# A change to a kernel

A Trainium2 kernel in raw Bass. Each change is traced through the code before it is run; then its result is given, and at the end why.

## The inputs

From the reference program:

~~~python
kernel_name = 'mk_lm_tower_d2_tok_ids2048_r4_48239a'
~~~

The reference program's inputs, by name, type and shape:

~~~text
x: int32 [8, 256]
L0_tok_Wq: float32 [4, 512, 128]
L0_tok_Wk: float32 [4, 512, 128]
L0_attn_Wr: float32 [2048, 512]
L0_attn_Wk: float32 [2048, 512]
L0_attn_Wv: float32 [2048, 512]
L0_attn_Wo: float32 [512, 2048]
L0_attn_time_decay: float32 [16, 128]
L0_attn_time_first: float32 [16, 128]
L0_attn_time_mix_k: float32 [1, 1, 512]
L0_attn_time_mix_v: float32 [1, 1, 512]
L0_attn_time_mix_r: float32 [1, 1, 512]
L0_ffn_w1: float32 [2048, 512]
L0_ffn_b1: float32 [2048]
L0_ffn_w2: float32 [512, 2048]
L0_ffn_b2: float32 [512]
L1_attn_Wq: float32 [512, 2048]
L1_attn_Wk: float32 [512, 2048]
L1_attn_Wv: float32 [512, 2048]
L1_attn_Wo: float32 [2048, 512]
L1_ffn_lut: float32 [16]
L1_ffn_gate_idx: int32 [1376, 512]
L1_ffn_up_idx: int32 [1376, 512]
L1_ffn_down_idx: int32 [512, 1376]
~~~

## The kernel

This version passes the check below. Parts that the changes do not touch are left out, as marked.

~~~python
from contextlib import ExitStack
import concourse.bass as bass
from concourse import mybir
ALU = mybir.AluOpType
ACT = mybir.ActivationFunctionType
AX = mybir.AxisListType
F32 = mybir.dt.float32
F16 = mybir.dt.float16
BF16 = mybir.dt.bfloat16
I32 = mybir.dt.int32
I16 = mybir.dt.int16
P = 128
B, S, D = 8, 256, 512
KT = D // P
NTOK = B * S
NT = NTOK // P
CH = 512
NC = NTOK // CH
TPC = CH // P
# ... lines 20 to 23 left out
PW = 2048
# ... lines 25 to 53 left out
PASSES = ((0, 0), (0, 1), (1, 0))
def build(nc, a):
    with ExitStack() as ctx:
        def sb(name, shape, dt):
            return ctx.enter_context(nc.sbuf_tensor(name, shape, dt))
        def sem(name):
            return ctx.enter_context(nc.semaphore(name))
# ... lines 61 to 77 left out
        rsum = sb("rsum", [P, 4], F32)
        rinv = sb("rinv", [P, 4], F32)
        work = sb("work", [P, WORK], F32)
        ps = ctx.enter_context(nc.psum_tensor("ps", [P, 8, 512], F32))
        dec_dram = a["glu_dec"]
        rw16 = nc.dram_tensor("rw16", (P, RW_PIECES, 2 * PW), F16, kind="Internal").ap()
# ... lines 84 to 87 left out
        def act_T(plane):
            return planes[:, plane, :].rearrange("p (k t) -> p k t", k=KT)
        tokT = [act_T(0), act_T(1)]
        def encR(half_, tt):
            at = (tt % TPC) * NTOK + (tt // TPC) * CH
            return planes[:, 2 + half_, at:at + D]
# ... lines 94 to 96 left out
        prob = w32(1024, 768)
        pT = [w16(1792 + i * 384, 768) for i in range(2)]
# ... lines 99 to 103 left out
        stg_full = [sem(f"stg_full{i}") for i in range(2)]
        consts_in, rest_in, b2_in = (sem(x) for x in (
            "consts_in", "rest_in", "b2_in"))
        w_ready, tw_hi, pet_in = (sem(x) for x in (
            "w_ready", "tw_hi", "pet_in"))
        setup_done, abs_done, wsum_ps, scale_done, b2_added = (sem(x) for x in (
            "setup_done", "abs_done", "wsum_ps", "scale_done", "b2_added"))
        dve_chain, act_chain, pool_chain, dec_chain = (sem(x) for x in (
# ... lines 112 to 121 stand in the diff
            "scored", "masked", "row_max", "exps", "inv_sum", "probs"))
        pT_ps, pT_hi, pT_split = (sem(x) for x in (
            "pT_ps", "pT_hi", "pT_split"))
        prob_hi, prob_lo, pT_in = (sem(x) for x in (
            "prob_hi", "prob_lo", "pT_in"))
        to_ps, to_free = (sem(x) for x in (
            "to_ps", "to_free"))
        cols_in = sem("cols_in")
        ln_stat, ln_rstd, ln_x_ready, ln_T, ln_hi, ln_done = (sem(x) for x in (
            "ln_stat", "ln_rstd", "ln_x_ready", "ln_T", "ln_hi", "ln_done"))
        mix_tmp, mix_y, mix_hi, mix_lo = (sem(x) for x in (
            "mix_tmp", "mix_y", "mix_hi", "mix_lo"))
        r_ps, k2_ps, v_ps = (sem(x) for x in (
            "r_ps", "k2_ps", "v_ps"))
        r_sb, k_sb, kv_sb, scan_done, s_sb, o32_sb, o_hi, o_lo = (sem(x) for x in (
            "r_sb", "k_sb", "kv_sb", "scan_done", "s_sb", "o32_sb", "o_hi", "o_lo"))
        rw_hi, rw_lo, rw_out, rw_acc = (sem(x) for x in (
            "rw_hi", "rw_lo", "rw_out", "rw_acc"))
        rw_stored = [sem(f"rw_stored{i}") for i in range(2)]
        rw32_in = [sem(f"rw32_in{i}") for i in range(2)]
        rw_in = [sem(f"rw_in{i}") for i in range(4)]
        wo_ps, wo_acc = (sem(x) for x in (
            "wo_ps", "wo_acc"))
        idx_in, dec_out = (sem(x) for x in (
            "idx_in", "dec_out"))
        gidx_in, gdec_mask, gdec_leaf, gdec_done = (sem(x) for x in (
            "gidx_in", "gdec_mask", "gdec_leaf", "gdec_done"))
        gsplit, gfree = (sem(x) for x in (
            "gsplit", "gfree"))
        h_ps, g32, g_hi, g_lo, ff_out, ff_bank, ff_acc = (sem(x) for x in (
            "h_ps", "g32", "g_hi", "g_lo", "ff_out", "ff_bank", "ff_acc"))
        mv_ps, mv_hi, mv_lo, mo_ps, mo_hi, mo_lo, mw_ps, mw_acc = (sem(x) for x in (
            "mv_ps", "mv_hi", "mv_lo", "mo_ps", "mo_hi", "mo_lo", "mw_ps", "mw_acc"))
        ga_ps, up_ps, silu_sb, prod_sb, gl_hi, gl_lo = (sem(x) for x in (
            "ga_ps", "up_ps", "silu_sb", "prod_sb", "gl_hi", "gl_lo"))
        out_sem, tick = (sem(x) for x in (
            "out_sem", "tick"))
        te, ve, se, ge = nc.tensor, nc.vector, nc.scalar, nc.gpsimd
# ... lines 160 to 170 left out
        def pe_project(u, bank, done, w, x, between=None):
            for kt in range(KT):
                if kt == 1 and between is not None:
                    between()
                for n, (i, j) in enumerate(PASSES):
                    mm = te.matmul(ps[:, bank, :], w(i, kt), x(j, kt), start=(kt == 0 and n == 0),
                                   stop=(kt == KT - 1 and n == 2))
            mm.then_inc(done, 1)
        def pe_scores(pe, u):
            pe.wait_ge(q_split, u + 1)
            pe.wait_ge(k_split, u + 1)
            for b in range(2):
                t0 = b * S
                first = ps[:, 2, b * P:b * P + P]
                second = ps[:, 3, b * S:b * S + S]
                for n, (i, j) in enumerate(PASSES):
                    te.matmul(first, qs[i][:, t0:t0 + P], ks[j][:, t0:t0 + P], start=(n == 0), stop=(n == 2))
                for n, (i, j) in enumerate(PASSES):
                    mm = te.matmul(second, qs[i][:, t0 + P:t0 + S], ks[j][:, t0:t0 + S], start=(n == 0), stop=(n == 2))
            mm.then_inc(scored, 1)
        def pe_transpose_probs(pe, u):
            pe.wait_ge(probs, u + 1)
            for b in range(2):
                for i in range(3):
                    at = b * 384 + i * P
                    mm = te.transpose(ps[:, 4 + b, i * P:i * P + P], prob[:, at:at + P], ident[:, :])
            mm.then_inc(pT_ps, 1)
        def act_q(act, u):
            act.wait_ge(q_ps, u + 1)
            se.activation(qs[0], ps[:, 0, :], ACT.Copy, scale=SCALE).then_inc(q_hi, 1)
        def act_k(act, u):
            act.wait_ge(k_ps, u + 1)
            se.activation(ks[0], ps[:, 1, :], ACT.Copy).then_inc(k_hi, 1)
        def dve_q(dve, u):
            dve.wait_ge(q_hi, u + 1)
            ve.scalar_tensor_tensor(qs[1], ps[:, 0, :], SCALE, qs[0], ALU.mult, ALU.subtract).then_inc(q_split, 1)
        def dve_k(dve, u):
            dve.wait_ge(k_hi, u + 1)
            ve.tensor_tensor(ks[1], ps[:, 1, :], ks[0], ALU.subtract).then_inc(k_split, 1)
        def dve_max(dve, u):
            dve.wait_ge(scored, u + 1)
            mask = causal.rearrange("p (b k) -> p b k", b=1).to_broadcast([P, 2, P])
            for x in (ps[:, 2, 0:S].rearrange("p (b k) -> p b k", b=2), ps[:, 3, :].rearrange("p (b k) -> p b k", b=2)[:, :, P:S]):
                ins = ve.tensor_tensor(x, x, mask, ALU.add)
            ins.then_inc(masked, 1)
            dve.wait_ge(masked, u + 1)
            ve.tensor_reduce(nmax[:, 0:2], ps[:, 2, 0:S].rearrange("p (b k) -> p b k", b=2), AX.X, ALU.max, negate=True)
            ve.tensor_reduce(nmax[:, 2:4], ps[:, 3, :].rearrange("p (b k) -> p b k", b=2), AX.X, ALU.max, negate=True).then_inc(row_max, 1)
        def act_exp(act, u):
            act.wait_ge(row_max, u + 1)
            for b in range(2):
                x = ps[:, 2, b * P:b * P + P]
                se.activation(x, x, ACT.Exp, bias=nmax[:, b:b + 1], accum_out=rsum[:, b:b + 1])
                x = ps[:, 3, b * S:b * S + S]
                last = se.activation(x, x, ACT.Exp, bias=nmax[:, 2 + b:3 + b], accum_out=rsum[:, 2 + b:3 + b])
            last.then_inc(exps, 1)
        def dve_norm(dve, u):
            dve.wait_ge(exps, u + 1)
            ve.reciprocal(rinv[:, :], rsum[:, :]).then_inc(inv_sum, 1)
            dve.wait_ge(inv_sum, u + 1)
            out = prob.rearrange("p (b k) -> p b k", b=2)
            w = rinv.rearrange("p (i b) -> p i b", i=2)
            ve.tensor_tensor(out[:, :, 0:P], ps[:, 2, 0:S].rearrange("p (b k) -> p b k", b=2),
                             w[:, 0, :].rearrange("p (b k) -> p b k", k=1).to_broadcast([P, 2, P]), ALU.mult)
            ve.tensor_tensor(out[:, :, P:384], ps[:, 3, :].rearrange("p (b k) -> p b k", b=2),
                             w[:, 1, :].rearrange("p (b k) -> p b k", k=1).to_broadcast([P, 2, S]), ALU.mult).then_inc(probs, 1)
        def dve_norm16(dve, u):
# ... lines 238 to 240 left out
            dve.wait_ge(exps, u + 1)
            ve.reciprocal(rinv[:, :], rsum[:, :]).then_inc(inv_sum, 1)
            dve.wait_ge(inv_sum, u + 1)
            out = prob16[0].rearrange("p (b k) -> p b k", b=2)
            w = rinv.rearrange("p (i b) -> p i b", i=2)
            ve.tensor_tensor(out[:, :, 0:P], ps[:, 2, 0:S].rearrange("p (b k) -> p b k", b=2),
                             w[:, 0, :].rearrange("p (b k) -> p b k", k=1).to_broadcast([P, 2, P]), ALU.mult)
            ve.tensor_tensor(out[:, :, P:384], ps[:, 3, :].rearrange("p (b k) -> p b k", b=2),
                             w[:, 1, :].rearrange("p (b k) -> p b k", k=1).to_broadcast([P, 2, S]), ALU.mult).then_inc(prob_hi, 1)
            dve.wait_ge(prob_hi, n + 1)
            for b in range(2):
                at = b * 384
                ve.scalar_tensor_tensor(prob16[1][:, at:at + P], ps[:, 2, b * P:b * P + P], rinv[:, b:b + 1],
                                        prob16[0][:, at:at + P], ALU.mult, ALU.subtract)
                ins = ve.scalar_tensor_tensor(prob16[1][:, at + P:at + 384], ps[:, 3, b * S:b * S + S], rinv[:, 2 + b:3 + b],
                                              prob16[0][:, at + P:at + 384], ALU.mult, ALU.subtract)
            ins.then_inc(prob_lo, 1)
        def sp_pT(sp, n):
            sp.wait_ge(prob_lo, n + 1)
            if n > 0:
                sp.wait_ge(mo_ps, n)
# ... lines 262 to 271 stand in the diff
        def nth(l, c, layers):
            return sum(x in layers for x, _ in TOK[:TOK.index((l, c)) + 1])
        OUT_AT = [TOK.index((LAYERS - 1, c)) + 1 for c in range(NC)]
        def outs_before(u):
            return TPC * sum(x < u for x in OUT_AT)
        LN_UNIT = OUT_AT[0] + 2
# ... lines 278 to 283 stand in the diff
            return act_T(4 + half_)[:, 2 * b + 1, c * CH:c * CH + 384]
        def ew_tile(l, half_, tt):
            at = l % 2 * 8192 + tt * 512 + half_ * 256
            return h16[:, at:at + 256]
        def ew_pair(l, half_, c, b):
            at = l % 2 * 8192 + (c * TPC + 2 * b) * 512
            return h16[:, at:at + 1024].rearrange("p (t i d) -> p t i d", t=2, i=2)[:, :, half_, :]
        h16 = h_flat.bitcast(F16)
        def tok_project0(pe, u, c, q, bank, done):
# ... lines 293 to 295 left out
            pe_project(u, bank, done, lambda i, kt: TOK_W[:, i, 0, q, kt, :], lambda j, kt: tokT[j][:, kt, c * CH:c * CH + CH])
        def tok_project(pe, u):
            l, c = TOK[u]
            if u > OUT_AT[0]:
                pe.wait_ge(to_free, outs_before(u - 1))
            if l == 0:
                tok_project0(pe, u, c, 0, 0, q_ps)
# ... lines 303 to 309 stand in the diff
            for q, done in ((0, q_ps), (1, k_ps)):
                for b in range(2):
                    for n, (i, j) in enumerate(PASSES):
                        te.matmul(ps[:, q, b * S:b * S + S], ew_tile(l, i, c * TPC + 2 * b)[:, q * P:q * P + P],
                                  p_cols(j, c, b)[:, 0:S], start=(n == 0), stop=False)
                    for n, (i, j) in enumerate(PASSES):
                        mm = te.matmul(ps[:, q, b * S + P:b * S + S], ew_tile(l, i, c * TPC + 2 * b + 1)[:, q * P:q * P + P],
                                       p_cols(j, c, b)[:, S:384], start=False, stop=(n == 2))
                mm.then_inc(done, 1)
        def ew_bank(u, b):
            return 7 if b == 1 else 6 if u == 0 or TOK[u - 1][0] == 0 else 2
        def tok_ew(pe, u, b):
            l, c = TOK[u]
            k = nth(l, c, (0, 1, 2)) - 1
            if b == 0:
                pe.wait_ge(enc_lo, KT * (c + 1))
                pe.wait_ge(w_ready, l + 2)
                if ew_bank(u, 0) == 2:
                    pe.wait_ge(probs, u + 1)
# ... lines 329 to 336 stand in the diff
                pe.wait_ge(ew_lo, 2 * k - 1 + b)
            for z in range(2):
                tt = c * TPC + 2 * b + z
                for kt in range(KT):
                    for n, (i, j) in enumerate(PASSES):
                        mm = te.matmul(ps[:, ew_bank(u, b), z * S:z * S + S].rearrange("p (q d) -> p q d", q=2),
                                       tokT[j][:, kt, tt * P:tt * P + P], TOK_W[:, i, l + 1, :, kt, :],
                                       start=(kt == 0 and n == 0), stop=(kt == KT - 1 and n == 2))
# ... lines 345 to 355 stand in the diff
                    te.matmul(at[:, 0:S], p_rows(x, c, b)[:, 0:P], pT[y][:, t0:t0 + S], start=(n == 0), stop=False)
                for n, (x, y) in enumerate(PASSES):
                    te.matmul(at[:, P:S], p_rows(x, c, b)[:, P:S], pT[y][:, t0 + S:t0 + 384], start=False, stop=(n == 2))
# ... lines 359 to 378 stand in the diff
            u = OUT_AT[c]
            if c == 0:
                pe.wait_ge(row_lo, NT)
# ... lines 382 to 388 stand in the diff
                b, late = i // 2, i % 2
                if c < 2 and n == 2:
                    pe.wait_ge(probs, u + 1)
                if c < 2 and n == 3:
# ... lines 393 to 396 left out
                terms = [(k0, P if late else 0)] + ([(k0 + 1, S)] if late else [])
                for z, (kk, at) in enumerate(terms):
                    for m, (x, y) in enumerate(PASSES):
                        mm = te.matmul(ps[:, TO_BANK[c][n], :], p_cols(y, c, b)[:, at:at + P], encR(x, kk),
# ... lines 401 to 421 left out
        def ln_dve_chunk(dve, f, c, chain):
            for j in range(TPC):
                ins = ve.bn_stats(stat[:, j, :], h[:, c * TPC + j, :])
            chain(ins)
            ln_dve_rstd(dve, f, c, chain)
        def ln_dve_rstd(dve, f, c, chain):
            for j in range(TPC):
                ins = ve.bn_aggr(mv[:, c * TPC + j, :], stat[:, j, :])
            chain(ins)
# ... lines 431 to 435 left out
        def ln_dve_x(dve, f, c, j):
# ... lines 437 to 442 left out
            ve.tensor_scalar(ln_x(e), h[:, tt, :].rearrange("p (k t) -> p k t", k=2), mv[:, tt, 0:1], rstd[:, tt:tt + 1], ALU.subtract,
                             ALU.mult).then_inc(ln_x_ready, 1)
        def ln_pe(pe, f, c, j):
            e = 16 * f + 4 * c + j
            pe.wait_ge(ln_x_ready, e + 1)
            if 4 <= e <= 44 or 48 <= e < 57:
                pe.wait_ge(ln_done, e)
            elif 2 <= e < 4 or e >= 57:
                pe.wait_ge(ln_done, e - 1)
            for kt in range(KT):
                mm = te.transpose(ln_bank(e)[:, kt * P:kt * P + P], ln_x(e)[:, kt // 2, kt % 2 * P:kt % 2 * P + P], ident[:, :])
            mm.then_inc(ln_T, 1)
        def ln_act(act, f, c, j):
# ... lines 456 to 458 left out
            src = ln_bank(e).rearrange("p (k t) -> p k t", k=KT)
            se.activation(tokT[0][:, :, tt * P:tt * P + P], src, ACT.Copy).then_inc(ln_hi, 1)
        def ln_dve_lo(dve, f, c, j):
# ... lines 462 to 464 left out
            src = ln_bank(e).rearrange("p (k t) -> p k t", k=KT)
            ve.tensor_tensor(tokT[1][:, :, tt * P:tt * P + P], src, tokT[0][:, :, tt * P:tt * P + P],
                             ALU.subtract).then_inc(ln_done, 1)
# ... lines 468 to 475 left out
        def out_tile(pe, n, bank, pairs, banks=2):
            pe.wait_ge(wo_acc, n + 3 - banks)
            for m, (x, y) in enumerate(pairs):
                mm = te.matmul(ps[:, bank, :], x, y, start=(m == 0), stop=(m == len(pairs) - 1))
# ... lines 480 to 483 left out
        mix = [[act_T(2 * i), act_T(2 * i + 1)] for i in range(3)]
# ... lines 485 to 544 left out
        def rw_pe_proj(pe, c, n):
# ... lines 546 to 551 left out
            for what, done, free in ((0, r_ps, r_sb), (1, k2_ps, k_sb), (2, v_ps, kv_sb)):
# ... lines 553 to 558 left out
                mm.then_inc(done, 1)
# ... lines 560 to 579 left out
        def rw_act(act, c, n):
# ... lines 581 to 584 left out
            se.activation(r_buf, ps[:, 0, :], ACT.Sigmoid).then_inc(r_sb, 1)
# ... lines 586 to 588 left out
            se.activation(k_buf, ps[:, 1, :], ACT.Copy).then_inc(k_sb, 1)
# ... lines 590 to 592 left out
            se.activation(oT[t % 4][0], o_buf, ACT.Copy).then_inc(o_hi, 1)
# ... lines 594 to 603 left out
        def rw_dve(dve, c, n):
# ... lines 605 to 607 left out
            ve.tensor_tensor(kv_buf[:, :, 1:257], k_buf.rearrange("p (b t) -> p b t", b=2),
                             ps[:, 2, :].rearrange("p (b t) -> p b t", b=2), ALU.mult).then_inc(kv_sb, 1)
# ... lines 610 to 613 left out
            for b in range(2):
                ins = ve.tensor_tensor_scan(s_buf[:, b, 1:257], w, kv_buf[:, b, 1:257], 0.0, ALU.mult, ALU.add)
            ins.then_inc(scan_done, 1)
# ... lines 617 to 619 left out
            ve.scalar_tensor_tensor(o_buf.rearrange("p (b t) -> p b t", b=2), kv_buf[:, :, 1:257], par[:, C_FIRST + n:C_FIRST + n + 1],
                                    s_buf[:, :, 0:256], ALU.mult, ALU.add).then_inc(s_sb, 1)
            dve.wait_ge(s_sb, t + 1)
            dve.wait_ge(r_sb, t + 1)
            ve.tensor_tensor(o_buf, o_buf, r_buf, ALU.mult).then_inc(o32_sb, 1)
        def rw_dve_lo(dve, t):
            dve.wait_ge(o_hi, t + 1)
            ve.tensor_tensor(oT[t % 4][1], o_buf, oT[t % 4][0], ALU.subtract).then_inc(o_lo, 1)
# ... lines 628 to 663 left out
        def dec_block(dve, i):
            k = [0]
            def done(ins, apart=False):
                k[0] += 1
                ins.then_inc(dec_chain, 1)
# ... lines 669 to 688 left out
            for b, n in ((0, 4), (1, 2), (2, 1)):
                pairs = dec_v[:, 0:8:8 // (2 * n), :].rearrange("p (n two) c -> p n two c", two=2)
                mask = dec_m[b].rearrange("p (n c) -> p n c", n=1).to_broadcast([P, n, DEC])
                ins = ve.copy_predicated(pairs[:, :, 0, :], mask, pairs[:, :, 1, :])
# ... lines 693 to 696 left out
            ins.then_inc(dec_chain, 1)
# ... lines 698 to 719 left out
        def gdec_dve_leaves(dve, b):
# ... lines 721 to 723 left out
            for j, v in reversed(list(enumerate(gdec_slots(b)))):
                if j == 0 and b >= 2:
                    dve.wait_ge(gfree, b - 1)
                ins = ve.tensor_scalar(v.bitcast(I32), idx, lutx[:, j:j + 1], lut[:, 2 * j:2 * j + 1], ALU.bitwise_and, ALU.bitwise_xor)
            ins.then_inc(gdec_leaf, 1)
# ... lines 729 to 736 left out
        def gdec_pool_split(pool, b):
# ... lines 738 to 741 left out
            ge.tensor_scalar(hi, x, 1.0, 0.0, ALU.mult, ALU.add).then_inc(gsplit, 1)
            pool.wait_ge(gsplit, b + 1)
            ge.tensor_tensor(lo, x, hi, ALU.subtract).then_inc(gfree, 1)
        def split(pool, k, before, dst, nth, n=PW):
            wait_apart(pool, stg_full[k], 16 + before * 16)
            for x in range(0, n, CH):
                ins = ge.tensor_scalar(dst[0][:, x:x + CH], stg[:, k, x:x + CH], 1.0, 0.0, ALU.mult, ALU.add)
            ins.then_inc(pool_chain, 1)
            pool.wait_ge(pool_chain, nth + 1)
            for x in range(0, n, CH):
                ins = ge.tensor_tensor(dst[1][:, x:x + CH], stg[:, k, x:x + CH], dst[0][:, x:x + CH], ALU.subtract)
            ins.then_inc(w_ready, 1)
# ... lines 754 to 758 left out
        def ff_pe_proj(pe, t):
# ... lines 760 to 764 left out
            if k == 0:
                pe.wait_ge(ln_done, 16 + 4 * (c + 1))
# ... lines 767 to 794 left out
        def ff_act(act, t):
# ... lines 796 to 800 left out
            se.activation(f32_buf[t % 2], ps[:, t % 3, :], ACT.Gelu, bias=par[:, C_B1 + t % HEADS:C_B1 + t % HEADS + 1]).then_inc(g32, 1)
# ... lines 802 to 804 left out
            se.activation(gT[t % FF_BUF][0], f32_buf[t % 2], ACT.Copy).then_inc(g_hi, 1)
        def ff_dve(dve, t):
            dve.wait_ge(g_hi, t + 1)
            ve.tensor_tensor(gT[t % FF_BUF][1], f32_buf[t % 2], gT[t % FF_BUF][0], ALU.subtract).then_inc(g_lo, 1)
# ... lines 809 to 827 left out
        def ff_pe(pe):
# ... lines 829 to 842 left out
            pe.wait_ge(ln_done, 44)
# ... lines 844 to 876 left out
        def ternary(pool, k, before, which, dst, nth):
# ... lines 878 to 880 left out
            for q in parts:
                ins = ge.tensor_scalar(x[:, q], x[:, q], wsc[:, 4 + which:5 + which], magic, ALU.mult, ALU.add)
            ins.then_inc(pool_chain, 1)
            pool.wait_ge(pool_chain, nth * 2 + PC_FF + 1)
            for q in parts:
                ins = ge.tensor_scalar(x[:, q], x[:, q], -magic, 1.0, ALU.add, ALU.mult)
            ins.then_inc(pool_chain, 1)
            pool.wait_ge(pool_chain, nth * 2 + PC_FF + 2)
            for q in parts:
                ins = ge.tensor_scalar(dst[:, q], x[:, q], 1.0, -1.0, ALU.min, ALU.max)
            ins.then_inc(w_ready, 1)
# ... lines 892 to 899 left out
        def mo_q(pe, p, s, j, which, between=None):
# ... lines 901 to 965 left out
        def mo_pe(pe, p, s, j, nround, nstep, rcond, scond):
# ... lines 967 to 970 left out
            if s == 0 and j == 0:
                pe.wait_ge(ln_done, 48)
# ... lines 973 to 995 left out
        def mo_act_v(act, p, s, j, bank=VB):
            n = p * 32 + 4 * s + j
            act.wait_ge(mv_ps, n + 1)
            se.activation(vT[s % 2][0][:, j, :], ps[:, bank, :], ACT.Copy).then_inc(mv_hi, 1)
        def mo_act_o(act, p, s, j):
            act.wait_ge(mo_ps, p * 32 + 4 * s + j + 1)
            se.activation(oH[s % 2][j][0], ps[:, OB, :], ACT.Copy).then_inc(mo_hi, 1)
# ... lines 1003 to 1018 left out
        def mo_dve_v(dve, p, s, j, bank=VB):
            n = p * 32 + 4 * s + j
            dve.wait_ge(mv_hi, n + 1)
            ve.tensor_tensor(vT[s % 2][1][:, j, :], ps[:, bank, :], vT[s % 2][0][:, j, :], ALU.subtract).then_inc(mv_lo, 1)
# ... lines 1023 to 1026 left out
        def mo_dve_o(dve, p, s, j):
            dve.wait_ge(mo_hi, p * 32 + 4 * s + j + 1)
            ve.tensor_tensor(oH[s % 2][j][1], ps[:, OB, :], oH[s % 2][j][0], ALU.subtract).then_inc(mo_lo, 1)
# ... lines 1030 to 1073 left out
        def gl_pe_part(pe, t, m, piece):
# ... lines 1075 to 1083 left out
            for kt in range(KT):
                for z, (i, j) in enumerate(PASSES):
                    at = kt * G_TILES[g] * P + m * P
                    mm = te.matmul(ps[:, 2 * (n % 2) + piece, :], glu_halves(g, piece)[i][:, at:at + P],
# ... lines 1088 to 1098 left out
        def gl_pe_out(pe, t):
# ... lines 1100 to 1103 left out
            for j in range(TPC):
                pairs = []
                for m in range(G_TILES[g]):
                    r = gl_rows(g, m)
                    pairs += [(hT[t % 2][m][x][0:r, j * P:j * P + P], glu_halves(g, 2)[y][0:r, m * D:m * D + D]) for x, y in PASSES]
                out_tile(pe, O_GL + 4 * t + j, gl_bank(t, j), pairs, 4 if t > 1 else 2)
        def gl_act_silu(act, t, m):
# ... lines 1111 to 1114 left out
            se.activation(sg_buf[n % 2], ps[:, 2 * (n % 2), :], ACT.Silu).then_inc(silu_sb, 1)
        def gl_act_hi(act, t, m):
# ... lines 1117 to 1120 left out
            se.activation(hT[t % 2][m][0], sg_buf[n % 2], ACT.Copy).then_inc(gl_hi, 1)
# ... lines 1122 to 1127 left out
        def gl_dve_prod(dve, t, m):
# ... lines 1129 to 1131 left out
            ve.tensor_tensor(sg_buf[n % 2], sg_buf[n % 2], ps[:, 2 * (n % 2) + 1, :], ALU.mult).then_inc(prod_sb, 1)
        def gl_dve_lo(dve, t, m):
            n = gl_base(t) + m
            dve.wait_ge(gl_hi, n + 1)
            ve.tensor_tensor(hT[t % 2][m][1], sg_buf[n % 2], hT[t % 2][m][0], ALU.subtract).then_inc(gl_lo, 1)
# ... lines 1137 to 1143 left out
        def mix_act_copy(act, f, c, j):
# ... lines 1145 to 1151 left out
            src = ln_bank(e).rearrange("p (k t) -> p k t", k=KT)
            se.activation(x_buf(c)[:, :, b, at:at + P], src, ACT.Copy).then_inc(ln_done, 1)
# ... lines 1154 to 1156 left out
        def mix_diff(dve, c, kt):
            q, x = 4 * c + kt, x_buf(c)
            if kt == 0:
                dve.wait_ge(ln_done, 4 * c + 4)
            if q >= 2:
                dve.wait_ge(mix_y, 3 * (q - 1))
            ve.tensor_tensor(mix_t(c, q % 2), x[:, kt, :, 1:257], x[:, kt, :, 0:256], ALU.subtract).then_inc(mix_tmp, 1)
        def mix_y_dve(dve, e):
# ... lines 1165 to 1171 left out
            ve.scalar_tensor_tensor(mix_out(e).rearrange("p (b t) -> p b t", b=2), mix_t(c, q % 2),
                                    par[:, col:col + 1], x_buf(c)[:, kt, :, 0:256], ALU.mult, ALU.add).then_inc(mix_y, 1)
        def mix_lo_dve(dve, e):
            dve.wait_ge(mix_hi, e + 1)
            ve.tensor_tensor(mix_dst(e, 1), mix_out(e), mix_dst(e, 0), ALU.subtract).then_inc(mix_lo, 1)
# ... lines 1177 to 1185 left out
        def mix_hi_act(act, e):
            act.wait_ge(mix_y, e + 1)
            se.activation(mix_dst(e, 0), mix_out(e), ACT.Copy).then_inc(mix_hi, 1)
# ... lines 1189 to 1191 left out
        def rw_split_act(act, j, parts=range(2)):
            act.wait_ge(rw_stored[j % 2], 16 * (j // 2 + 1))
            for x in parts:
                act.wait_ge(rw32_in[x], 16 * (j + 1))
                at = j % 2 * 2 * PW + x * RW_HALF
                se.activation(wa[:, at:at + RW_HALF], stg[:, 0, x * RW_HALF:x * RW_HALF + RW_HALF], ACT.Copy).then_inc(rw_hi, 1)
        def rw_split_pool(pool, j):
            at = j % 2 * 2 * PW
            for z in range(2):
                pool.wait_ge(rw_hi, 2 * j + z + 1)
                for x in range(z * RW_HALF, z * RW_HALF + RW_HALF, CH):
                    ins = ge.tensor_tensor(wa[:, at + PW + x:at + PW + x + CH], stg[:, 0, x:x + CH], wa[:, at + x:at + x + CH], ALU.subtract)
                ins.then_inc(rw_lo, 1)
# ... lines 1205 to 1208 left out
        assert LN_UNIT == MU - 5
        def tok_scores(pe, u, ew0):
            pe.wait_ge(q_split, u + 1)
            pe.wait_ge(k_split, u + 1)
            for b in range(2):
                t0 = b * S
                for n, (i, j) in enumerate(PASSES):
                    te.matmul(ps[:, 3, b * S:b * S + S], qs[i][:, t0 + P:t0 + S], ks[j][:, t0:t0 + S], start=(n == 0), stop=(n == 2))
            if ew0:
                pe.wait_ge(ew_lo, ew0)
            for b in range(2):
                t0 = b * S
                for n, (i, j) in enumerate(PASSES):
                    mm = te.matmul(ps[:, 2, b * P:b * P + P], qs[i][:, t0:t0 + P], ks[j][:, t0:t0 + P], start=(n == 0), stop=(n == 2))
            mm.then_inc(scored, 1)
        def tok_pe(pe):
            pe.wait_ge(w_ready, 1)
            for kt in range(KT):
                pe.wait_ge(enc_lo, kt + 1)
                for q, done in ((0, q_ps), (1, k_ps)):
                    for n, (i, j) in enumerate(PASSES):
                        mm = te.matmul(ps[:, q, :], TOK_W[:, i, 0, q, kt, :], tokT[j][:, kt, 0:CH], start=(kt == 0 and n == 0),
                                       stop=(kt == KT - 1 and n == 2))
                    if kt == KT - 1:
                        mm.then_inc(done, 1)
# ... lines 1234 to 1240 stand in the diff
                l, c = TOK[u]
                tok_project(pe, u + 1)
                if u in OUT_AT:
# ... lines 1244 to 1267 stand in the diff
            tok_project(pe, u + 1)
            tok_pt(pe, u)
            tok_scores(pe, u + 1, 0)
            tok_out(pe, 2, (0, 1))
            u = MU - 1
            pe_transpose_probs(pe, u)
            pe.wait_ge(abs_done, 2 * F_GROUPS)
            te.matmul(ps[:, 3, 0:8], ones, wsum[:, :], start=True, stop=True).then_inc(wsum_ps, 1)
# ... lines 1276 to 1278 left out
        def tok_act_out(act, c, tiles=range(TPC)):
            for n in tiles:
                act.wait_ge(to_ps, TPC * c + n + 1)
                se.activation(h[:, c * TPC + TOK_OUT[n], :], ps[:, TO_BANK[c][n], :], ACT.Copy).then_inc(to_free, 1)
        def tok_act_ew(act, u, b):
            l, c = TOK[u]
            act.wait_ge(ew_ps, 2 * nth(l, c, (0, 1, 2)) - 1 + b)
            se.activation(ew_pair(l + 1, 0, c, b), ps[:, ew_bank(u, b), :].rearrange("p (t d) -> p t d", t=2), ACT.Copy).then_inc(ew_hi, 1)
        def cols_act(act, ns):
            for n in ns:
                c = n // KT
                act.wait_ge(enc32, n + 1)
                se.activation(tokT[0][:, n % KT, c * CH:c * CH + CH], tok_tmp[n % 4], ACT.Copy).then_inc(enc_hi, 1)
        def tok_w_dst(i, x):
            at = 8192 + x * 4096 + i * 1024
            return wa[:, at:at + 1024]
        def tok_w_act(act, i):
# ... lines 1296 to 1309 stand in the diff
            se.activation(chunk_rows(0, TOK[u][1], 1), pT_view, ACT.Copy).then_inc(pt_hi, 1)
        def tok_act_abs(act, k):
            act.wait_ge(stg_full[1], 16 * (LAYERS // 2 + k + 1))
            col = k % 2 * 4 + k // 2
            se.activation(stg[:, 1, :], stg[:, 1, :], ACT.Abs, accum_out=wsum[:, col:col + 1]).then_inc(abs_done, 1)
        def rows_act(act, rows):
# ... lines 1316 to 1324 stand in the diff
            tok_w_act(act, 1)
            cols_act(act, (2, 3, 4, 5))
            act_q(act, 0)
            act_k(act, 0)
# ... lines 1329 to 1340 left out
            for u in range(1, MU - 2):
                l, c = TOK[u]
# ... lines 1343 to 1351 left out
                elif u in OUT_AT:
                    tok_act_out(act, OUT_AT.index(u))
                rows_act(act, ROWS_AT.get(u - 1, ()))
                if u in ABS_AT and u not in ABS_LATE:
                    tok_act_abs(act, ABS_AT.index(u))
# ... lines 1357 to 1363 left out
                if u == LN_UNIT:
                    ln_chunk(act, mix_act_copy, 0, 0)
                act_exp(act, u + 1)
                if u == MU - 4:
                    mix_hi_act(act, 0)
                    mix_hi_act(act, 1)
                if u in ABS_LATE:
# ... lines 1371 to 1378 stand in the diff
            tok_act_pT(act, u)
            mix_hi_act(act, 6)
            act_q(act, u + 1)
            act_k(act, u + 1)
# ... lines 1383 to 1399 left out
        def tok_dve_ew(dve, u, b):
            l, c = TOK[u]
            dve.wait_ge(ew_hi, 2 * nth(l, c, (0, 1, 2)) - 1 + b)
            ve.tensor_tensor(ew_pair(l + 1, 1, c, b), ps[:, ew_bank(u, b), :].rearrange("p (t d) -> p t d", t=2),
                             ew_pair(l + 1, 0, c, b), ALU.subtract).then_inc(ew_lo, 1)
        def cols_dve(dve, ns):
            for n in ns:
# ... lines 1407 to 1412 left out
                ve.scalar_tensor_tensor(tok_tmp[n % 4].rearrange("p (b t) -> p b t", b=2),
                                        tok_cols[:, c * CH:c * CH + CH].rearrange("p (b t) -> p b t", b=2), iota[:, kt:kt + 1],
                                        peT[:, kt:kt + 1, :].to_broadcast([P, 2, S]), ALU.is_equal, ALU.add).then_inc(enc32, 1)
        def cols_lo(dve, ns):
            for n in ns:
                c = n // KT
                dve.wait_ge(enc_hi, n + 1)
                ve.tensor_tensor(tokT[1][:, n % KT, c * CH:c * CH + CH], tok_tmp[n % 4], tokT[0][:, n % KT, c * CH:c * CH + CH],
                                 ALU.subtract).then_inc(enc_lo, 1)
        def rows_dve(dve, r):
            if r < 4:
                dve.wait_ge(enc_lo, NT - 3 + r)
            else:
# ... lines 1426 to 1447 stand in the diff
                cols_lo(dve, (n - 2,))
                cols_dve(dve, (n,))
            cols_lo(dve, (4, 5))
            dve_q(dve, 0)
            dve_k(dve, 0)
            cols_dve(dve, (6, 7))
# ... lines 1454 to 1460 stand in the diff
            dve_k(dve, 1)
            cols_dve(dve, COLS_AT[0][:1])
            tok_dve_ew(dve, 0, 1)
# ... lines 1464 to 1470 stand in the diff
                dve_k(dve, u + 1)
                cols_dve(dve, COLS_AT.get(u, ()))
                if l < LAYERS - 1:
# ... lines 1474 to 1478 left out
                if l < LAYERS - 1:
                    tok_dve_ew(dve, u, 1)
                if u == MU - 4:
# ... lines 1482 to 1492 stand in the diff
                    rows_dve(dve, r)
                if u == OUT_AT[0]:
                    dve.wait_ge(to_free, TPC)
# ... lines 1496 to 1523 left out
            dve_norm(dve, u + 1)
# ... lines 1525 to 1530 left out
            chain(ve.tensor_scalar(wsc[:, 2:4], wsc[:, 0:2], 1.0 / (FF * D), 1e-8, ALU.mult, ALU.max))
            ve.reciprocal(wsc[:, 4:6], wsc[:, 2:4]).then_inc(scale_done, 1)
# ... lines 1533 to 1561 left out
        def _(sp):
            sp.dma_start(tok_cols[:, 0:CH], a["tok_cols"][:, 0:CH]).then_inc(consts_in, 16)
            sp.dma_start(mask32, a["consts"][:, P:P + 132]).then_inc(consts_in, 16)
            sp.dma_start(peT[:, 0, :], a["consts"][:, K_PET:K_PET + S]).then_inc(consts_in, 16)
            sp.dma_start(peT[:, 1:KT, :].rearrange("p k t -> p (k t)"), a["consts"][:, K_PET + S:K_PET + KT * S]).then_inc(pet_in, 16)
# ... lines 1567 to 1577 left out
                sp.dma_start(stg[:, 0, at:at + RW_HALF], a["rw_w"][j][:, at:at + RW_HALF]).then_inc(rw32_in[x], 16)
            def load_ff(i):
                sp.dma_start(stg[:, i % 2, :], a["ff_w"][i]).then_inc(stg_full[i % 2], 16)
            def load_abs(i):
# ... lines 1582 to 1587 stand in the diff
                sp.wait_ge(rw_lo, 2 * j + 2)
                sp.dma_start(rw16[:, j, :], wa[:, j % 2 * 2 * PW:(j % 2 + 1) * 2 * PW]).then_inc(rw_stored[j % 2], 16)
            def load_rw(q):
                if q < 2:
                    if q == 0:
                        sp.wait_ge(ew_ps, 2 * (MU - NC))
# ... lines 1594 to 1606 left out
                if RW_SLOT[q] < 2:
                    at = 8192 if RW_SLOT[q] == 0 else 0
                    dst = wa[:, at:at + 8192].rearrange("p (a n) -> p a n", a=2)
                    src = rw16[:, 2 * g:2 * g + 2, :]
                else:
                    x = 2 * RW_SLOT[q] - 2
                    dst = planes[:, x:x + 2, :].rearrange("p a (k t) -> p (a k) t", k=KT)[:, :, CH:3 * CH]
                    src = rw16[:, 2 * g:2 * g + 2, :].rearrange("p a (k t) -> p (a k) t", k=KT)
                sp.dma_start(dst, src).then_inc(rw_in[RW_SLOT[q]], 16)
            for j in range(RW_PIECES - 1):
                if j == RW_PIECES - 2:
                    load_rw(0)
                if j in ABS_AT[:-1]:
                    sp.wait_ge(abs_done, ABS_AT.index(j) + 1)
                    load_abs(ABS_AT.index(j) + 1)
                sp.wait_ge(rw_lo, 2 * j + 1)
                load_rw32(j + 1, 0)
# ... lines 1624 to 1629 stand in the diff
                sp.dma_start(dec_idx, a["glu_idx"][:, i * DEC:i * DEC + DEC]).then_inc(idx_in, 16)
            def store_dec(i):
                sp.wait_ge(dec_chain, i * DEC_OPS + 3 + 1)
                if i < DEC_BLOCKS - 1:
# ... lines 1634 to 1687 left out
            for n in range(MO_PAIRS * 32):
                sp_pT(sp, n)
                if n in MO_LOAD_AT:
                    load_mo(8 + MO_LOAD_AT.index(n))
                if n == GL_LOAD_AT[0]:
                    sp.wait_ge(dec_out, 16 * DEC_BLOCKS + 16)
                if n in GL_LOAD_AT:
                    load_gl(GL_LOAD_AT.index(n))
# ... lines 1696 to 1707 left out
        def _(pool):
            for i in range(LAYERS):
                pool.wait_ge(tw_hi, i + 1)
                for x in range(0, 1024, CH):
                    ins = ge.tensor_tensor(tok_w_dst(i, 1)[:, x:x + CH], stg[:, i % 2, x:x + CH], tok_w_dst(i, 0)[:, x:x + CH], ALU.subtract)
                ins.then_inc(w_ready, 1)
            for u in range(MU):
                for r in ROWS_AT.get(u - 1, ()):
                    pool.wait_ge(row_hi, r + 1)
                    ge.tensor_tensor(encR(1, r), tok_tmp[r % 4], encR(0, r), ALU.subtract).then_inc(row_lo, 1)
# ... lines 1718 to 1720 left out
            def ffn_piece(g, k):
                dst = weight_slot("ffn", g)[:, k * PW:k * PW + PW]
                ternary(pool, k, P_FF[k] + g, k, dst, 2 * g + k)
# ... lines 1724 to 1768 left out
        def _(act):
            se.dma_start(stg[:, 0, 0:1024], a["tok_w"][0]).then_inc(stg_full[0], 16)
            se.dma_start(stg[:, 1, 0:1024], a["tok_w"][1]).then_inc(stg_full[1], 16)
            tok_act(act)
            se.activation(wtmp[:, :], par[:, C_DECAY:C_DECAY + HEADS], ACT.Exp).then_inc(act_chain, 1)
            act.wait_ge(act_chain, 1)
            se.activation(wdec[:, :], wtmp[:, :], ACT.Exp, scale=-1.0).then_inc(act_chain, 1)
# ... lines 1776 to 1796 left out
        def _(dve):
            k = [0]
            def chain(ins):
                k[0] += 1
                ins.then_inc(dve_chain, 1)
# ... lines 1802 to 1807 left out
            ve.memset(rsum[:, :], 0.0).then_inc(dec_out, 16)
# ... lines 1809 to 1823 left out
            for b in range(2):
                for x in (kv_buf, s_buf):
                    ins = ve.memset(x[:, b, 0:1], 0.0)
# ... lines 1827 to 1879 left out
        def _(pe):
# ... lines 1881 to 1907 left out
            for t in range(len(GL_T)):
                if t < len(GL_T) - 1:
                    if t in (1, 2):
                        pe.wait_ge(ln_done, 48 + 4 * (t + 2))
# ... lines 1912 to 1943 left out
    parts, at = [], 0
# ... lines 1945 to 1961 left out
        np.eye(P, dtype=f), np.where(i[None, :] > i[:, None], f(-1e30), f(0)),
# ... lines 1963 to 1977 left out
~~~

## The check

Each version is built for the chip and then run in the instruction-level simulator with its race detector on. The run must end, and the outputs must be finite and agree with the reference within bounds. A version can fail by a data race, a semaphore race, a deadlock, NaN or inf, wrong values, a read of memory that it has not written, or a refusal by the build. The simulator fills memory that was never written with NaN and refuses most reads of bytes that still belong to an earlier tile.

## Change 1, to the kernel above

~~~diff
--- before.py
+++ after.py
@@ -112,10 +112,12 @@
             "dve_chain", "act_chain", "pool_chain", "dec_chain"))
         enc32, enc_hi, enc_lo, row32, row_hi, row_lo = (sem(x) for x in (
             "enc32", "enc_hi", "enc_lo", "row32", "row_hi", "row_lo"))
-        ew_ps, ew_hi, ew_lo, p1_hi, p1_lo = (sem(x) for x in (
-            "ew_ps", "ew_hi", "ew_lo", "p1_hi", "p1_lo"))
-        pt_ps, pt_hi, pt_lo, pr_ps, pr_hi, pr_lo = (sem(x) for x in (
-            "pt_ps", "pt_hi", "pt_lo", "pr_ps", "pr_hi", "pr_lo"))
+        ew_ps, ew_hi, ew_lo, p1_hi = (sem(x) for x in (
+            "ew_ps", "ew_hi", "ew_lo", "p1_hi"))
+        p1T_in = [sem(f"p1T_in{c}") for c in range(NC)]
+        pr_in = [sem(f"pr_in{c}") for c in range(NC)]
+        pt_ps, pt_hi, pt_lo = (sem(x) for x in (
+            "pt_ps", "pt_hi", "pt_lo"))
         q_ps, k_ps, q_hi, k_hi, q_split, k_split = (sem(x) for x in (
             "q_ps", "k_ps", "q_hi", "k_hi", "q_split", "k_split"))
         scored, masked, row_max, exps, inv_sum, probs = (sem(x) for x in (
@@ -262,10 +264,10 @@
             sp.dma_start_transpose(pT_all, prob_all).then_inc(pT_in, 16)
         pT_view = ps[:, 4:6, 0:384]
         def act_pT(act, u):
-            act.wait_ge(pT_ps, u + 1)
+            act.wait_ge(pT_ps, nth(*TOK[u], (1, 2, 3)))
             se.activation(pT[0].rearrange("p (b k) -> p b k", b=2), pT_view, ACT.Copy).then_inc(pT_hi, 1)
         def dve_pT(dve, u):
-            dve.wait_ge(pT_hi, u + 1)
+            dve.wait_ge(pT_hi, nth(*TOK[u], (1, 2, 3)))
             ve.tensor_tensor(pT[1].rearrange("p (b k) -> p b k", b=2), pT_view,
                              pT[0].rearrange("p (b k) -> p b k", b=2), ALU.subtract).then_inc(pT_split, 1)
         TOK = [(0, 0), (0, 1), (1, 0), (0, 2), (1, 1), (2, 0), (0, 3), (1, 2), (3, 0), (2, 1), (1, 3), (2, 2), (3, 1), (2, 3), (3, 2), (3, 3)]
@@ -278,6 +280,41 @@
         TOK_W = wa[:, 8192:16384].rearrange("p (i l q k d) -> p i l q k d", i=2, l=LAYERS, q=2, k=KT)
         def chunk_rows(half_, c, which):
             return act_T(4 + half_)[:, which:which + 3:2, c * CH:c * CH + 384]
+        def sp_turn(sp, c, src, done):
+            for half_ in range(2):
+                for b in range(2):
+                    dst = act_T(4 + half_)[:, 2 * b + 1 - src, c * CH:c * CH + 384].rearrange("p (n q) -> p n q", n=3)
+                    sp.dma_start_transpose(dst, act_T(4 + half_)[:, 2 * b + src, c * CH:c * CH + 384]).then_inc(done, 16)
+        def sp_p1(sp, u):
+            sp.wait_ge(probs, u + 1)
+            sp_turn(sp, TOK[u][1], 0, p1T_in[TOK[u][1]])
+        def sp_pr(sp, u):
+            sp.wait_ge(pt_lo, nth(*TOK[u], (1, 2, 3)))
+            sp_turn(sp, TOK[u][1], 1, pr_in[TOK[u][1]])
+        def dve_norm_rows(dve, u):
+            c = TOK[u][1]
+            dve.wait_ge(exps, u + 1)
+            ve.reciprocal(rinv[:, :], rsum[:, :]).then_inc(inv_sum, 1)
+            dve.wait_ge(inv_sum, u + 1)
+            out = chunk_rows(0, c, 0)
+            low = chunk_rows(1, c, 0)
+            w = rinv.rearrange("p (i b) -> p i b", i=2)
+            ve.tensor_tensor(out[:, :, 0:P], ps[:, 2, 0:S].rearrange("p (b k) -> p b k", b=2),
+                             w[:, 0, :].rearrange("p (b k) -> p b k", k=1).to_broadcast([P, 2, P]), ALU.mult)
+            ve.tensor_tensor(out[:, :, P:384], ps[:, 3, :].rearrange("p (b k) -> p b k", b=2),
+                             w[:, 1, :].rearrange("p (b k) -> p b k", k=1).to_broadcast([P, 2, S]), ALU.mult).then_inc(p1_hi, 1)
+            dve.wait_ge(p1_hi, nth(0, c, (0,)))
+            for b in range(2):
+                ve.scalar_tensor_tensor(low[:, b, 0:P], ps[:, 2, b * P:b * P + P], rinv[:, b:b + 1],
+                                        out[:, b, 0:P], ALU.mult, ALU.subtract)
+                ins = ve.scalar_tensor_tensor(low[:, b, P:384], ps[:, 3, b * S:b * S + S], rinv[:, 2 + b:3 + b],
+                                              out[:, b, P:384], ALU.mult, ALU.subtract)
+            ins.then_inc(probs, 1)
+        def tok_dve_norm(dve, u):
+            if TOK[u][0] == 0:
+                dve_norm_rows(dve, u)
+            else:
+                dve_norm(dve, u)
         def p_rows(half_, c, b):
             return act_T(4 + half_)[:, 2 * b, c * CH:c * CH + 384]
         def p_cols(half_, c, b):
@@ -303,7 +340,7 @@
                 tok_project0(pe, u, c, 1, 1, k_ps)
                 return
             if l == 1:
-                pe.wait_ge(pT_split, TOK.index((0, c)) + 1)
+                pe.wait_ge(p1T_in[c], 64)
             else:
                 pe.wait_ge(pt_lo, nth(l - 1, c, (1, 2, 3)))
             pe.wait_ge(ew_lo, 2 * nth(l - 1, c, (0, 1, 2)))
@@ -329,8 +366,6 @@
             else:
                 if u > LN_UNIT:
                     pe.wait_ge(ln_done, TPC)
-                if u > 0 and nth(*TOK[u - 1], (1, 2)) > 0:
-                    pe.wait_ge(pr_lo, nth(*TOK[u - 1], (1, 2)))
                 if u in OUT_AT:
                     pe.wait_ge(to_free, TPC * OUT_AT.index(u) + 2)
             if k > 0:
@@ -345,11 +380,11 @@
             mm.then_inc(ew_ps, 1)
         def tok_pt(pe, u):
             l, c = TOK[u]
-            pe.wait_ge(pT_split, u + 1)
+            pe.wait_ge(pT_split, nth(l, c, (1, 2, 3)))
             if l == 1:
-                pe.wait_ge(p1_lo, nth(0, c, (0,)))
+                pe.wait_ge(probs, TOK.index((0, c)) + 1)
             else:
-                pe.wait_ge(pr_lo, nth(l - 1, c, (1, 2)))
+                pe.wait_ge(pr_in[c], 64 * (l - 1))
             for b in range(2):
                 at, t0 = ps[:, 4 + b, :], b * 384
                 for n, (x, y) in enumerate(PASSES):
@@ -359,20 +394,6 @@
                 for n, (x, y) in enumerate(PASSES):
                     mm = te.matmul(at[:, S:384], p_rows(x, c, b)[:, S:384], pT[y][:, t0 + S:t0 + 384], start=(n == 0), stop=(n == 2))
             mm.then_inc(pt_ps, 1)
-        def tok_pr(pe, u):
-            l, c = TOK[u]
-            if u == LN_UNIT:
-                pe.wait_ge(ln_done, TPC)
-            for b in range(2):
-                pe.wait_ge(ew_lo, 2 * nth(l, c, (0, 1, 2)) - 1 + b)
-                at, t0 = ps[:, 6 + b, :], b * 384
-                for n, (x, y) in enumerate(PASSES):
-                    te.matmul(at[:, P:384], pT[y][:, t0 + S:t0 + 384], p_rows(x, c, b)[:, P:384], start=(n == 0), stop=False)
-                for n, (x, y) in enumerate(PASSES):
-                    te.matmul(at[:, P:S], pT[y][:, t0 + P:t0 + S], p_rows(x, c, b)[:, 0:P], start=False, stop=(n == 2))
-                for n, (x, y) in enumerate(PASSES):
-                    mm = te.matmul(at[:, 0:P], pT[y][:, t0:t0 + P], p_rows(x, c, b)[:, 0:P], start=(n == 0), stop=(n == 2))
-            mm.then_inc(pr_ps, 1)
         TOK_OUT = [1, 3, 0, 2]
         TO_BANK = [(6, 7, 3, 6), (6, 7, 3, 6), (6, 7, 0, 1), (6, 7, 4, 5)]
         def tok_out(pe, c, tiles=range(TPC)):
@@ -382,7 +403,7 @@
             if c > 1:
                 pe.wait_ge(ln_done, TPC)
             pe.wait_ge(ew_lo, 2 * nth(*TOK[u - 1], (0, 1, 2)))
-            pe.wait_ge(pr_lo, nth(*TOK[u - 1], (1, 2)))
+            pe.wait_ge(ew_lo, 2 * nth(*TOK[u - 1], (0, 1, 2)))
             pe.wait_ge(pt_lo, nth(LAYERS - 1, c, (1, 2, 3)))
             for n in tiles:
                 i = TOK_OUT[n]
@@ -1234,7 +1255,7 @@
             tok_scores(pe, 0, 0)
             tok_ew(pe, 0, 0)
             tok_project(pe, 1)
-            pe_transpose_probs(pe, 0)
+            pe.wait_ge(probs, 1)
             tok_ew(pe, 0, 1)
             tok_scores(pe, 1, 0)
             for u in range(1, MU - 2):
@@ -1244,24 +1265,22 @@
                     tok_out(pe, OUT_AT.index(u))
                 if l < LAYERS - 1:
                     tok_ew(pe, u, 0)
-                if TOK[u - 1][0] > 0:
-                    pe.wait_ge(pt_lo, nth(*TOK[u - 1], (1, 2, 3)))
+                if l > 0:
+                    if nth(*TOK[u - 1], (1, 2, 3)) > 0:
+                        pe.wait_ge(pt_lo, nth(*TOK[u - 1], (1, 2, 3)))
+                    pe_transpose_probs(pe, u)
                 else:
-                    pe.wait_ge(pT_split, u)
-                pe_transpose_probs(pe, u)
+                    pe.wait_ge(probs, u + 1)
                 if u in OUT_AT:
                     pe.wait_ge(to_free, outs_before(u + 1))
                 tok_scores(pe, u + 1, 2 * nth(l, c, (0, 1, 2)) - 1 if l < LAYERS - 1 and ew_bank(u, 0) == 2 else 0)
                 if l < LAYERS - 1:
                     tok_ew(pe, u, 1)
                 if u == LN_UNIT:
-                    pe.wait_ge(pr_lo, nth(*TOK[u - 1], (1, 2)))
                     pe.wait_ge(ew_lo, 2 * nth(l, c, (0, 1, 2)))
                     ln_chunk(pe, ln_pe, 0, 0)
                 if l > 0:
                     tok_pt(pe, u)
-                if l in (1, 2):
-                    tok_pr(pe, u)
             u = MU - 2
             pe.wait_ge(pt_lo, nth(*TOK[u - 1], (1, 2, 3)))
             pe_transpose_probs(pe, u)
@@ -1296,14 +1315,7 @@
             act.wait_ge(stg_full[i % 2], 16 * (i // 2 + 1))
             se.activation(tok_w_dst(i, 0), stg[:, i % 2, 0:1024], ACT.Copy).then_inc(tw_hi, 1)
         def tok_act_pT(act, u):
-            l, c = TOK[u]
-            if l == 0:
-                act.wait_ge(probs, u + 1)
-                se.activation(chunk_rows(0, c, 0), prob.rearrange("p (b k) -> p b k", b=2), ACT.Copy).then_inc(p1_hi, 1)
-                act.wait_ge(pT_ps, u + 1)
-                se.activation(chunk_rows(0, c, 1), pT_view, ACT.Copy).then_inc(pT_hi, 1)
-                act.wait_ge(p1_lo, nth(0, c, (0,)))
-            else:
+            if TOK[u][0] > 0:
                 act_pT(act, u)
         def tok_act_pt(act, u):
             act.wait_ge(pt_ps, nth(*TOK[u], (1, 2, 3)))
@@ -1316,9 +1328,6 @@
             for r in rows:
                 act.wait_ge(row32, r + 1)
                 se.activation(encR(0, r), tok_tmp[r % 4], ACT.Copy).then_inc(row_hi, 1)
-        def tok_act_pr(act, u):
-            act.wait_ge(pr_ps, nth(*TOK[u], (1, 2)))
-            se.activation(chunk_rows(0, TOK[u][1], 0), ps[:, 6:8, 0:384], ACT.Copy).then_inc(pr_hi, 1)
         def tok_act(act):
             tok_w_act(act, 0)
             cols_act(act, (0, 1))
@@ -1371,8 +1380,6 @@
                     tok_act_abs(act, ABS_AT.index(u))
                 if l > 0:
                     tok_act_pt(act, u)
-                if l in (1, 2):
-                    tok_act_pr(act, u)
                 if u == MU - 3:
                     mix_hi_act(act, 5)
             u = MU - 2
@@ -1426,22 +1433,11 @@
                 dve.wait_ge(row_lo, r - 3)
             ve.scalar_tensor_tensor(tok_tmp[r % 4], row, tok_rows[:, r:r + 1], pe_rows[:, r % 2, :], ALU.is_equal, ALU.add).then_inc(row32, 1)
         def tok_dve_pT(dve, u):
-            l, c = TOK[u]
-            if l == 0:
-                dve.wait_ge(p1_hi, nth(0, c, (0,)))
-                ve.tensor_tensor(chunk_rows(1, c, 0), prob.rearrange("p (b k) -> p b k", b=2), chunk_rows(0, c, 0),
-                                 ALU.subtract).then_inc(p1_lo, 1)
-                dve.wait_ge(pT_hi, u + 1)
-                ve.tensor_tensor(chunk_rows(1, c, 1), pT_view, chunk_rows(0, c, 1), ALU.subtract).then_inc(pT_split, 1)
-            else:
+            if TOK[u][0] > 0:
                 dve_pT(dve, u)
         def tok_dve_pt(dve, u):
             dve.wait_ge(pt_hi, nth(*TOK[u], (1, 2, 3)))
             ve.tensor_tensor(chunk_rows(1, TOK[u][1], 1), pT_view, chunk_rows(0, TOK[u][1], 1), ALU.subtract).then_inc(pt_lo, 1)
-        def tok_dve_pr(dve, u):
-            l, c = TOK[u]
-            dve.wait_ge(pr_hi, nth(l, c, (1, 2)))
-            ve.tensor_tensor(chunk_rows(1, c, 0), ps[:, 6:8, 0:384], chunk_rows(0, c, 0), ALU.subtract).then_inc(pr_lo, 1)
         def tok_dve(dve, chain, setup):
             cols_dve(dve, (0, 1))
             for n in range(2, 6):
@@ -1454,7 +1450,7 @@
             setup()
             dve_max(dve, 0)
             cols_lo(dve, (6, 7))
-            dve_norm(dve, 0)
+            tok_dve_norm(dve, 0)
             tok_dve_ew(dve, 0, 0)
             tok_dve_pT(dve, 0)
             dve_q(dve, 1)
@@ -1464,7 +1460,7 @@
             cols_dve(dve, COLS_AT[0][1:])
             dve_max(dve, 1)
             cols_lo(dve, COLS_AT[0])
-            dve_norm(dve, 1)
+            tok_dve_norm(dve, 1)
             for u in range(1, MU - 2):
                 l, c = TOK[u]
                 dve_q(dve, u + 1)
@@ -1482,11 +1478,9 @@
                     mix_diff(dve, 0, 0)
                     mix_y_dve(dve, 0)
                     mix_y_dve(dve, 1)
-                dve_norm(dve, u + 1)
+                tok_dve_norm(dve, u + 1)
                 if l > 0:
                     tok_dve_pt(dve, u)
-                if l in (1, 2):
-                    tok_dve_pr(dve, u)
                 if u > 1:
                     cols_lo(dve, COLS_AT.get(u, ()))
                 for r in ROWS_AT.get(u, ()):
@@ -1582,6 +1576,7 @@
                 sp.dma_start(stg[:, 1, :], a["ff_w"][i]).then_inc(stg_full[1], 16)
             sp.wait_ge(w_ready, LAYERS - 1)
             load_rw32(0, 0), load_rw32(0, 1)
+            sp_p1(sp, 0)
             sp.wait_ge(w_ready, LAYERS)
             load_abs(0)
             def store_rw(j):
@@ -1624,6 +1619,10 @@
                 sp.wait_ge(rw_lo, 2 * j + 2)
                 load_rw32(j + 1, 1)
                 store_rw(j)
+                if TOK[j + 1][0] == 0:
+                    sp_p1(sp, j + 1)
+                if TOK[j][0] in (1, 2):
+                    sp_pr(sp, j)
             load_rw(1)
             store_rw(RW_PIECES - 1)
             def load_idx(i):
~~~

### Trace

1. Hunks in order.
- Semaphores: `p1_lo`, `pr_ps`, `pr_hi`, `pr_lo` go; `p1T_in[4]` and `pr_in[4]` come.
- `act_pT`/`dve_pT` count by `nth(..., (1, 2, 3))`.
- New `sp_turn`, `sp_p1`, `sp_pr`, `dve_norm_rows`, `tok_dve_norm` touch planes 4 and 5, banks 2 and 3, `rinv`.
- `tok_project` waits on `p1T_in`; `tok_ew` loses a `pr_lo` wait; `tok_pt` has new waits.
- `tok_pr` goes (banks 6, 7), with its ACT and DVE halves; `tok_out` and the LN unit lose `pr_lo`.
- Layer-0 units no longer transpose on PE.
- SP issues transposes between the rw loads and stores.

2. Indices. `OUT_AT` is [9, 13, 15, 16]. LN_UNIT = 11 = MU - 5, so MU = 16. Layer-0 units are 0, 1, 3, 6; layer 1: 2, 4, 7, 10; layer 2: 5, 9, 11, 13; layer 3: 8, 12, 14, 15.

3. Do the transposed blocks have the layout that the matmuls expect? `p_rows` is k-slot 2b and `p_cols` is 2b+1. With src=0, `sp_turn` reads 2b and writes 2b+1; with src=1 the reverse. The destination `p (n q) -> p n q`, n=3, gives three 128x128 blocks, each transposed in place, as `pe_transpose_probs` did block by block. `tok_pt` gives (Pl00 P00)^T, (Pl10 P00 + Pl11 P10)^T and (Pl11 P11)^T, and transposing those blocks yields what the removed `tok_pr` computed. Hi and lo halves are moved separately, so the split survives.

4. Are the transposes legal? They are issued from SP, an HWDGE queue, into SBUF, on 128 partitions. The halves feed the same matmuls as before; the dtype line of `planes` is left out, but the sizes match a 2-byte plane (`[:, :, CH:3*CH]` is loaded from F16 `rw16`). Starts are multiples of 512 elements, so 32-byte alignment holds. The Trainium skill's DMA page warns of two transposing streams in flight together; all printed transposes are on SP, one stream.

5. `dve_norm_rows` operands: one PSUM tensor input each, SBUF output, `rinv` as scalar. `out[:, :, P:384]` is [P,2,256], matching `ps[:, 3, :]` and the broadcast. `p1_hi` is waited at `nth(0, c, (0,))` = 1, 2, 3, 4 for units 0, 1, 3, 6, one increment each, before `low` reads `out`. `probs` rises after the last low write and stays one per unit. Both scores banks are still held until that increment, and PE waits on `probs` at u+1 in the new else branch before `tok_scores(u + 1)`. Banks 2 and 3 are safe.

6. Counters for `p1T_in[c]`: four DMAs, 64. PE waits 64 before projecting (1,c); a full total is the only waited value. For `pr_in[c]`, layer 1 brings 64, layer 2 brings 128; `tok_pt` waits 64 at l=2 and 128 at l=3. Could the second batch fill the first wait? It is issued after `pt_lo` of (2,c), which follows a `tok_pt` that already passed 64. It cannot.

7. Overwrites by the new DMAs. `sp_pr` writes rows after `pt_lo` of that unit, so `tok_pt` has read them; the earlier `sp_p1` read of those rows ended before PE projected (1,c). Cols read by `sp_pr(l)` are next written by `tok_act_pt` and `tok_dve_pt` of l+1, behind `pt_ps`, behind PE's wait on `pr_in`. Cols written by `sp_p1` are overwritten behind PE's `p1T_in` wait. For unit (1,0): u=2, `pt_lo`=1, DMA, then unit 5 waits 64. For the last, (2,3) is 13 and unit 15 waits 128. These chains are complete.

8. Banks 4 and 5. At u with l>0, PE waits `pt_lo` at the count through u-1: u=2 gives 0 (skipped, first use), u=4 gives 1, u=7 gives 3. `pT_ps` rises only for l>0 units, and ACT and DVE count them the same way: u=2 is 1, u=15 is 12. `tok_pt` waits `pT_split` at the same number. `prob` is rewritten only by `dve_norm` for l>0; DVE's previous `dve_pT` waited on the transposes that read it. The exact place of `tok_dve_pT` in the loop is left out but unchanged.

9. Banks 6 and 7 without `tok_pr`. `tok_ew` b=0 uses bank 6 at u = 0, 1, 2, 4, 7 only, guarded by `ew_lo` at 2k-1; b=1 uses bank 7 with 2k. `tok_out(0)` at u=9 waits `ew_lo` 16, covering all earlier use.

10. The removed `tok_pr` also held `if u == LN_UNIT: pe.wait_ge(ln_done, TPC)`. Does `tok_out(1)` at u=13 now write banks 6 and 7 while LN chunk 0, transposed at u=11, is still being read? Its own LN wait is only for `c > 1`, and `tok_ew(13, 1)` comes afterwards. This looks like a fault. However, the readers are the ACT copies of `mix_act_copy`, issued at LN_UNIT before `act_exp(act, u + 1)`, that is before exp of unit 12. PE in iteration 12 runs `pe_transpose_probs(pe, 12)`, waiting `probs` 13, which needs `exps` 13. The skill's PSUM page calls ScalarE's queue strict FIFO, though that is issue order. Beyond it, `tok_out(1)` waits `pt_lo` for unit 12, also behind later ACT work. The kernel leans on this in `act_exp`, where one increment on the last activation covers four. It holds if the detector counts one engine's completion as ordered; the existing `last.then_inc(exps, 1)` rests on that too. This is a narrower ordering than before.

11. Could SP's in-order waits close a cycle? In iteration j SP loads piece j+1 and stores piece j, then waits `probs` j+2 (j = 0, 2, 5), then `pt_lo` for unit j. `probs` j+2 comes from iteration j of ACT and DVE; `pt_lo` of unit j from the end of iteration j. Piece j+1 is already loaded by then. Piece j+2 needs SP iteration j+1, after compute iteration j. `load_abs` at j already waits for ACT's abs of iteration j, so SP is paced alongside. First: `sp_p1(sp, 0)` needs `probs` 1, which the rw pieces do not feed. Last: `sp_pr(13)` precedes `load_rw(0)`, whose `ew_ps` 24 is met at unit 13. ACT's exact split placement and the value of RW_PIECES are left out; `j == RW_PIECES - 2` pairing with the last ew fits 16.

12. Later reuse of planes 4 and 5 by mix for chunk 0: the last DMA there belongs to unit 5, waited by PE before `tok_pt(8)`, well before u=12. Semaphores total about 125, under the 256 on the core, of which some are reserved.

13. Weighing: layout, counters and overwrites all close. The riskiest places are bank 6/7 at u=13, closed by `pe.wait_ge(probs, u + 1)` behind ACT's order, and SP pacing, which rests partly on unseen lines. The riskiest new access is the transpose into rows in `sp_pr`, closed by `pe.wait_ge(pr_in[c], 64 * (l - 1))`. The forecast is a pass.

Verdict before the run: it passes the check (chance of passing: 77 in 100).

### Result

The version passed the check. It also gave the right result on a Trainium2 chip.

## Why change 1 passed

A near version failed with a semaphore race:

~~~text
SemaphoreRace: SP (I-83) increments semaphore 127:p1T_in from 64 to 80 and is not ordered after PE (I-9584)'s wait for it >= 64, which can be met by SP (I-70) (incremented it to 16), SP (I-71) (incremented it to 32), SP (I-72) (incremented it to 48), SP (I-73) (incremented it to 64) and also by SP (I-71) (incremented it to 32), SP (I-72) (incremented it to 48), SP (I-73) (incremented it to 64) and this update: on hardware the wait may pass after either.
~~~

From that version to this one:

~~~diff
--- before.py
+++ after.py
@@ -113,8 +113,10 @@
         enc32, enc_hi, enc_lo, row32, row_hi, row_lo = (sem(x) for x in (
             "enc32", "enc_hi", "enc_lo", "row32", "row_hi", "row_lo"))
-        ew_ps, ew_hi, ew_lo, p1_hi, p1T_in = (sem(x) for x in (
-            "ew_ps", "ew_hi", "ew_lo", "p1_hi", "p1T_in"))
-        pt_ps, pt_hi, pt_lo, pr_in = (sem(x) for x in (
-            "pt_ps", "pt_hi", "pt_lo", "pr_in"))
+        ew_ps, ew_hi, ew_lo, p1_hi = (sem(x) for x in (
+            "ew_ps", "ew_hi", "ew_lo", "p1_hi"))
+        p1T_in = [sem(f"p1T_in{c}") for c in range(NC)]
+        pr_in = [sem(f"pr_in{c}") for c in range(NC)]
+        pt_ps, pt_hi, pt_lo = (sem(x) for x in (
+            "pt_ps", "pt_hi", "pt_lo"))
         q_ps, k_ps, q_hi, k_hi, q_split, k_split = (sem(x) for x in (
             "q_ps", "k_ps", "q_hi", "k_hi", "q_split", "k_split"))
@@ -286,8 +288,8 @@
         def sp_p1(sp, u):
             sp.wait_ge(probs, u + 1)
-            sp_turn(sp, TOK[u][1], 0, p1T_in)
+            sp_turn(sp, TOK[u][1], 0, p1T_in[TOK[u][1]])
         def sp_pr(sp, u):
             sp.wait_ge(pt_lo, nth(*TOK[u], (1, 2, 3)))
-            sp_turn(sp, TOK[u][1], 1, pr_in)
+            sp_turn(sp, TOK[u][1], 1, pr_in[TOK[u][1]])
         def dve_norm_rows(dve, u):
             c = TOK[u][1]
@@ -339,5 +341,5 @@
                 return
             if l == 1:
-                pe.wait_ge(p1T_in, 64 * nth(0, c, (0,)))
+                pe.wait_ge(p1T_in[c], 64)
             else:
                 pe.wait_ge(pt_lo, nth(l - 1, c, (1, 2, 3)))
@@ -383,5 +385,5 @@
                 pe.wait_ge(probs, TOK.index((0, c)) + 1)
             else:
-                pe.wait_ge(pr_in, 64 * nth(l - 1, c, (1, 2)))
+                pe.wait_ge(pr_in[c], 64 * (l - 1))
             for b in range(2):
                 at, t0 = ps[:, 4 + b, :], b * 384
~~~

The likeliest break was completion counting on the new SP transposes. Each `sp_turn` issues four DMAs of 16, so a batch adds 64. The near version put every chunk's batches on one `p1T_in`. Its message shows I-83 raising 64 to 80 while PE's wait for 64 may still be pending, so I-71, I-72, I-73 and I-83 could meet it without I-70. I-83 is likely the first transpose of chunk 1: `sp_p1(sp, 1)` waits only for `probs` 2, and PE can supply unit 1's scores before it reaches the wait in `tok_project(pe, 2)`.

The rule comes from the message, and the DMA page agrees: DMAs in flight together on one semaphore can fill each other's count, so an intermediate total then identifies no transfer.

Here `p1T_in[c]` receives exactly one batch, and `pe.wait_ge(p1T_in[c], 64)` needs all of it. `pr_in[c]` receives two batches, and `pe.wait_ge(pr_in[c], 64 * (l - 1))` waits for 64, then 128. The second batch is issued only after `pt_lo` of (2,c), which follows the `tok_pt` that already passed 64. A shared `pr_in` likely had the same fault, but the message names only `p1T_in` (not run alone).

The trace in hindsight. The forecast was right. Step 6 decided it: one 64-count batch per `p1T_in[c]`, and the second `pr_in[c]` batch held behind the first wait. It did not spell out that other chunks' batches are what separate semaphores keep away. Step 5's "`rinv` as scalar" holds only for the `scalar_tensor_tensor` calls: the two `tensor_tensor` calls of `dve_norm_rows` read it as a broadcast tensor, from SBUF, so each still has one PSUM input.

Step 10's condition, "It holds if the detector counts one engine's completion as ordered", is consistent with the pass: LN's ACT reads precede `exps` 13 and so PE's wait for `probs` 13. Steps 4, 8 and 11 lean on left-out lines (the dtype of `planes`, the place of `tok_dve_pT`, ACT's split placement, RW_PIECES). Step 12's "about 125" semaphores agrees with the printed declarations, which add up to 125 after the change. The run settles that the transposes are accepted, SP does not deadlock and the result is right, on the chip too.

To carry over. When engine copies become batches of DMAs, check for each semaphore whether a later batch is ordered neither after the consumer's wait for an earlier total nor after the increments which that wait counts. If so, give each chunk its own semaphore, or order the later batch behind that wait or behind those increments.
